# A change to a kernel

A Trainium2 kernel in raw Bass. Each change is traced through the code before it is run; then its result is given, and at the end why.

## The inputs

From the reference program:

~~~python
kernel_name = 'mk_xattn_seq_d1_seqx_r4_ac4c1b'
_drawn_inputs = setup_inputs
def setup_inputs(seed: int=0):
    np.random.seed(seed)
    _w = jnp.asarray
    def _rec_inputs():
        import jax
        import jax.numpy as jnp
        _rk = jax.random.key(seed)
        x = -0.0002928 + 1 * jax.random.normal(jax.random.fold_in(_rk, 1), (8, 256, 256), jnp.float32)
        _lenS = 256 - jax.random.randint(jax.random.fold_in(_rk, 7), (8,), 0, max(1, 256 // 4) + 1, jnp.int32)
        _lenS2 = 256 - jax.random.randint(jax.random.fold_in(_rk, 8), (8,), 0, max(1, 256 // 4) + 1, jnp.int32)
        _ctx_768P = jax.random.normal(jax.random.fold_in(_rk, 11), (8, 16, 192), jnp.float32)
        _ctx_768c = jax.random.dirichlet(jax.random.fold_in(_rk, 511), 0.3 * jnp.ones((16,), jnp.float32), (8, 256))
        _ctx_768t = jnp.einsum('bsk,bkd->bsd', _ctx_768c, _ctx_768P)
        _ctx_768t = _ctx_768t * jax.lax.rsqrt(jnp.mean(jnp.square(_ctx_768t)) + 1e-12) * 0.953939
        ctx_768 = 2.09791e-05 + 1.00001 * (_ctx_768t + 0.3 * jax.random.normal(jax.random.fold_in(_rk, 611), (8, 256, 192), jnp.float32))
        return (x, ctx_768)
    x, ctx_768 = _rec_inputs()
    def _L0_xattn_setup():
        import jax, jax.numpy as jnp
        import numpy as np
        D_Q, D_CTX, N_HEADS, HEAD_DIM = (256, 192, 16, 64)
        INNER = N_HEADS * HEAD_DIM
        EPS = 1e-05
        def _layernorm(x, gamma, beta):
            mu = jnp.mean(x, axis=-1, keepdims=True)
            var = jnp.var(x, axis=-1, keepdims=True)
            return (x - mu) * jax.lax.rsqrt(var + EPS) * gamma + beta
        key = jax.random.key(seed)
        ks = jax.random.split(key, 8)
        B, NQ, NC = (4, 256, 256)
        s_q = 1.0 / np.sqrt(D_Q)
        s_c = 1.0 / np.sqrt(D_CTX)
        s_i = 1.0 / np.sqrt(INNER)
        return {'x': jax.random.normal(ks[0], (B, NQ, D_Q), jnp.float32), 'context': jax.random.normal(ks[1], (B, NC, D_CTX), jnp.float32), 'Wq': jax.random.normal(ks[2], (D_Q, INNER), jnp.float32) * s_q, 'Wk': jax.random.normal(ks[3], (D_CTX, INNER), jnp.float32) * s_c, 'Wv': jax.random.normal(ks[4], (D_CTX, INNER), jnp.float32) * s_c, 'Wo': jax.random.normal(ks[5], (INNER, D_Q), jnp.float32) * s_i, 'bo': jnp.zeros((D_Q,), jnp.float32), 'gamma': jnp.ones((D_Q,), jnp.float32), 'beta': jnp.zeros((D_Q,), jnp.float32)}
    _L0_xattn_all = _L0_xattn_setup()
    _L0_xattn_in = {k: v for k, v in _L0_xattn_all.items() if k in ('Wq', 'Wk', 'Wv', 'Wo', 'bo', 'gamma', 'beta')}
    del _L0_xattn_all
    return {'x': x, 'ctx_768': ctx_768, 'L0_xattn_Wq': _L0_xattn_in['Wq'], 'L0_xattn_Wk': _L0_xattn_in['Wk'], 'L0_xattn_Wv': _L0_xattn_in['Wv'], 'L0_xattn_Wo': _L0_xattn_in['Wo'], 'L0_xattn_bo': _L0_xattn_in['bo'], 'L0_xattn_gamma': _L0_xattn_in['gamma'], 'L0_xattn_beta': _L0_xattn_in['beta']}
def setup_inputs(seed=0):
    import zlib
    import numpy as np
    out = dict(_drawn_inputs(seed))
    spreads = {'L0_xattn_bo': (0.0, 0.1), 'L0_xattn_gamma': (1.0, 0.2), 'L0_xattn_beta': (0.0, 0.309)}
    factors = {}
    for name, (base, spread) in spreads.items():
        noise = np.random.default_rng([zlib.crc32(name.encode()), seed]).standard_normal(out[name].shape)
        drawn = base * np.exp(spread * noise) if base else spread * noise
        out[name] = jnp.asarray(drawn.astype(out[name].dtype))
    for name, factor in factors.items():
        out[name] = (out[name] * factor).astype(out[name].dtype)
    return out
~~~

## The kernel

This version passes the check below. Parts that the changes do not touch are left out, as marked.

~~~python
import concourse.bass as bass
from concourse import mybir
from contextlib import ExitStack
def cross_attention_block(nc, x, ctx_in, w_q, w_k, w_v, w_o, b_o, gamma, beta, out):
    fp32 = mybir.dt.float32
    fp32r = mybir.dt.float32r
    ALU = mybir.AluOpType
    ACT = mybir.ActivationFunctionType
    AX = mybir.AxisListType.X
    P = 128
    SEQS, ROWS, D = x.shape
    D_CTX = ctx_in.shape[2]
    INNER = w_q.shape[1]
    HEAD = 64
    HALF = P // 2
    PAIRS = INNER // P
    RT = ROWS // P
    DT = D // P
    EPS = 1e-5
    SCALE = HEAD ** -0.5
    GROUP = 4
    BATCH = 2
    HEADS = 2 * BATCH
    PER_SEQ = PAIRS // BATCH
    STEPS = SEQS * PER_SEQ
    LOOP_STEPS, LOOPS = 2 * PER_SEQ, 3
    LAST = STEPS + 2
    CT = 3
    CREST = D_CTX - P
# ... lines 30 to 32 left out
    K0, Q0, V0, O0, TILES = 0, 2, 4, 6, 8
    QUART, PIECE = INNER // 4, INNER // 2
    QK_TILES = (K0, K0 + 1, Q0, Q0 + 1)
    def quarter(n):
        return [(i, n * QUART, (n + 1) * QUART) for i in QK_TILES]
    PIECES = quarter(0) + quarter(1) + [(i, 0, PIECE) for i in (V0, V0 + 1)]
    PIECES += quarter(2) + [(O0, 0, PIECE)] + [(i, PIECE, INNER) for i in (V0, V0 + 1)]
    PIECES += quarter(3) + [(O0, PIECE, INNER), (O0 + 1, 0, PIECE), (O0 + 1, PIECE, INNER)]
    FOR_K = {0: 2, 2: 6, 4: 12, 6: 19}
    FOR_Q = {0: 4, 2: 8, 4: 14, 6: 21}
    FOR_V = {0: 10, 1: 17}
    FOR_O = {0: 15, 1: 22, 2: 23, 3: 24}
    LO_VECTOR = (0, 4, 5, 8, 9, 13, 16)
    LO_POOL = (1, 2, 3, 6, 7, 10, 11, 12, 14, 15, 17, 18, 19, 20, 21, 22, 23)
    WARM = 6
    with ExitStack() as ctx:
        def sb(name, shape, dt=fp32):
            return ctx.enter_context(nc.sbuf_tensor(name, shape, dt))
        def bank(name):
            return ctx.enter_context(nc.psum_tensor(name, [P, 512], fp32))
        def sem(name):
            return ctx.enter_context(nc.semaphore(name))
        w_raw = sb("w_raw", [P, TILES, INNER])
        w_hi = sb("w_hi", [P, TILES, INNER], fp32r)
        w_lo = sb("w_lo", [P, TILES, INNER], fp32r)
# ... lines 58 to 71 left out
        h_hi = sb("h_hi", [P, 2, DT, ROWS], fp32r)
        h_lo = sb("h_lo", [P, 2, DT, ROWS], fp32r)
        c_t = sb("c_t", [P, 2, CT, ROWS], fp32r)
        qk_hi = sb("qk_hi", [P, BATCH, 2, ROWS], fp32r)
        qk_lo = sb("qk_lo", [P, BATCH, 2, ROWS], fp32r)
        v_sb = sb("v_sb", [P, 2, RT, GROUP * P])
        neg_max = sb("neg_max", [P, HEADS, RT])
# ... lines 79 to 89 left out
        w1_ps = bank("w1_ps")
        def qk_banks(u):
            return (mix_ps, o_ps) if u == 0 else (w0_ps, w1_ps)
        def context_bank(b):
            return {0: st_ps[0], 1: o_ps}.get(b, w1_ps)
        w_in = [sem(f"w_in{i}") for i in range(len(PIECES))]
        x_loaded = [sem("x_loaded0"), sem("x_loaded1")]
        c_loaded = [sem("c_loaded0"), sem("c_loaded1")]
# ... lines 98 to 108 left out
        x_norm_ready = sem("x_norm_ready")
        x_bias_ready = sem("x_bias_ready")
        x_turned = sem("x_turned")
        c_turned = sem("c_turned")
        h_full_ready = sem("h_full_ready")
# ... lines 114 to 116 left out
        h_lo_ready = sem("h_lo_ready")
        c_hi_ready = sem("c_hi_ready")
        c_lo_ready = sem("c_lo_ready")
        projected = sem("projected")
        qk_hi_ready = sem("qk_hi_ready")
        qk_lo_ready = sem("qk_lo_ready")
        v_made = sem("v_made")
        v_ready = sem("v_ready")
# ... lines 125 to 128 left out
        scaled = sem("scaled")
        turned = sem("turned")
        prob_t_ready = [sem("prob_t_ready_even"), sem("prob_t_ready_odd")]
        mixed = sem("mixed")
        mix_hi_ready = sem("mix_hi_ready")
        mix_lo_ready = sem("mix_lo_ready")
        o_added = sem("o_added")
        y_part = sem("y_part")
        y_ready = sem("y_ready")
        y_free = [sem("y_free0"), sem("y_free1")]
        block = ctx.enter_context(nc.Block())
        def of_seq(u, offset, first=0):
            b, rest = divmod(u - offset, PER_SEQ)
            return b if rest == 0 and first <= b < SEQS else None
        def walk(engine, step, first):
            for u in range(-1, first):
                step(u, lambda n: 0)
            with engine.Fori(0, LOOPS) as turn:
                for u in range(first, first + LOOP_STEPS):
                    step(u, lambda n: turn * n)
            for u in range(first + LOOP_STEPS * LOOPS, LAST):
                step(u, lambda n: 0)
        def before(n, pieces):
            return sum(1 for piece in pieces if piece < n)
        def high_ready(engine, n):
            engine.wait_ge(w_hi_ready, n)
        def low_ready(engine, n):
            engine.wait_ge(w_lo_ready, before(n, LO_VECTOR))
            engine.wait_ge(w_lo_pool_ready, before(n, LO_POOL))
        LOAD, STATS, TURN_C, NORM, SPLIT_C, SPLIT_H, PUT = -5, -4, -4, -3, -3, -2, PER_SEQ + 1
        @block.sync
        def _(sp):
            def number(n):
                return n if isinstance(n, int) else sp.snap(n)
            def load_weight(n):
                i, c0, c1 = PIECES[n]
                dst = w_raw[:, i, c0:c1]
                if i in (Q0, Q0 + 1):
                    sp.dma_start(dst, w_q[(i - Q0) * P:(i - Q0 + 1) * P, c0:c1])\
                        .then_inc(w_in[n], 16)
                elif i < O0:
                    w = w_k if i < Q0 else w_v
                    if i in (K0, V0):
                        sp.dma_start(dst, w[0:P, c0:c1]).then_inc(w_in[n], 16)
                    else:
                        for half in range(2):
                            sp.dma_start(w_raw[half * HALF:(half + 1) * HALF, i, c0:c1],
                                         w[P:D_CTX, c0:c1]).then_inc(w_in[n], 16)
                else:
                    first = ((i - O0) * GROUP + c0 // D) * P
                    rows = w_o[first:first + (c1 - c0) // D * P, :]
                    sp.dma_start(dst.rearrange("p (g n) -> p g n", n=D),
                                 rows.rearrange("(g p) n -> p g n", p=P)).then_inc(w_in[n], 16)
            def load_x(b, sequence):
                sp.dma_start(x_in[:, b % 2, :, :], x_v[sequence]).then_inc(x_loaded[b % 2], 16)
            def load_c(b, sequence):
                sp.dma_start(c_in[:, b % 2, :, :], c_v[sequence]).then_inc(c_loaded[b % 2], 16)
            load_x(0, 0)
            for n in range(0, 10):
                load_weight(n)
            load_x(1, 1)
            load_c(1, 1)
            for n in range(10, len(PIECES)):
                load_weight(n)
            def step(u, turns):
                b = of_seq(u, LOAD, 2)
                if b is not None:
                    sequence, used = number(b + turns(2)), number(b - 1 + turns(2))
                    sp.wait_ge(x_norm_ready, used)
                    sp.wait_ge(x_bias_ready, used)
                    load_x(b, sequence)
                    sp.wait_ge(c_turned, used)
                    load_c(b, sequence)
                b = of_seq(u, PUT)
                if u == LAST - 1:
                    sp.wait_ge(y_ready, SEQS)
                    sp.dma_start(y_v[SEQS - 1, :, 0, :], y_sb[:, b % 2, 0, :])\
                        .then_inc(y_free[b % 2], 16)
                elif b is not None:
                    sequence, added = number(b + turns(2)), number(b + 1 + turns(2))
                    sp.wait_ge(y_ready, added)
                    sp.dma_start(y_v[sequence], y_sb[:, b % 2, :, :]).then_inc(y_free[b % 2], 16)
            walk(sp, step, 3)
            sp.wait_ge(y_free[0], 16 * (SEQS // 2 + 1))
            sp.wait_ge(y_free[1], 16 * (SEQS // 2 + 2))
        @block.gpsimd
        def _(pool):
# ... lines 216 to 225 left out
            def weight_lo(n):
                i, c0, c1 = PIECES[n]
                pool.wait_ge(w_hi_ready, n + 1)
                nc.gpsimd.tensor_tensor(w_lo[:, i, c0:c1], w_raw[:, i, c0:c1],
                                        w_hi[:, i, c0:c1].bitcast(fp32), ALU.subtract)\
                    .then_inc(w_lo_pool_ready, 1)
            def deviation(b):
                pool.wait_ge(var_ready, b + 1)
                nc.gpsimd.tensor_tensor(rstd[:, :], var_eps[:, :], neg_half[:, :], ALU.pow)\
                    .then_inc(rstd_ready, 1)
            def bias(b):
                for r in range(RT):
                    last = nc.gpsimd.tensor_tensor(x_bias[:, b % 2, r, :], x_in[:, b % 2, r, :],
                                                   bo_b[:, :], ALU.add)
                last.then_inc(x_bias_ready, 1)
# ... lines 241 to 244 left out
            def hidden_lo(b):
                pool.wait_ge(h_hi_ready, DT * b)
                for d in range(DT):
                    nc.gpsimd.tensor_tensor(h_lo[:, b % 2, d, :], h_full[:, d, :],
                                            h_hi[:, b % 2, d, :].bitcast(fp32),
                                            ALU.subtract).then_inc(h_lo_ready, 1)
            def step(u, turns):
                if u == 1:
                    weight_lo(14)
                b = of_seq(u, NORM, 1)
                if b is not None:
                    deviation(b)
                if 0 <= u < STEPS:
                    for e in range(HEADS):
                        pool.wait_ge(inv_ready, HEADS * u + e + 1)
                        for r in range(RT):
                            last = nc.gpsimd.tensor_scalar(prob[:, e, r, :], prob[:, e, r, :],
                                                           inv[:, e, r:r + 1], SCALE,
                                                           ALU.mult, ALU.mult)
                        last.then_inc(scaled, 1)
                        if e == 1 and u in (1, 2):
                            weight_lo({1: 15, 2: 21}[u])
                for n in {0: (10, 11, 12), 1: (17, 18, 19, 20), 3: (23,)}.get(u, ()):
                    weight_lo(n)
                b = of_seq(u, SPLIT_H, 1)
                if b is not None:
                    hidden_lo(b)
                if u == 2:
                    weight_lo(22)
                    pool.wait_ge(bo_in, 16)
                    bias(0)
                if b is not None:
                    if b >= 2:
                        pool.wait_ge(y_ready, b - 1)
                    pool.wait_ge(x_norm_ready, b + 1)
                    bias(b)
# ... lines 281 to 283 left out
        def _(act):
            act.dma_start(c_in[:, 0, :, :], c_v[0]).then_inc(c_loaded[0], 16)
            def weight_hi(n):
                i, c0, c1 = PIECES[n]
                act.wait_ge(w_in[n], 32 if i in (K0 + 1, V0 + 1) else 16)
                nc.scalar.activation(w_hi[:, i, c0:c1], w_raw[:, i, c0:c1], ACT.Copy)\
                    .then_inc(w_hi_ready, 1)
            def context_hi(b, ps):
                nc.scalar.activation(c_t[:, b % 2, 0, :], ps[:, 0:ROWS], ACT.Copy)
                nc.scalar.activation(c_t[HALF:P, b % 2, 1, :], ps[HALF:P, ROWS:2 * ROWS], ACT.Copy)\
                    .then_inc(c_hi_ready, 1)
            def hidden(b, ps):
                for d in range(DT):
                    last = nc.scalar.activation(h_full[:, d, :], ps[:, d * ROWS:(d + 1) * ROWS],
                                                ACT.Identity, bias=beta_c[:, d:d + 1],
                                                scale=gamma_c[:, d:d + 1])
                    last.then_inc(h_full_ready, 1)
            weight_hi(0)
            act.wait_ge(c_turned, 1)
            context_hi(0, st_ps[0])
            for n in (1, 2, 3):
# ... lines 305 to 315 left out
            def step(u, turns):
                def values_out(n, ps):
                    act.wait_ge(v_made, n + 1 + turns(8))
                    nc.scalar.activation(v_sb[:, n // RT % 2, n % RT, :], ps[:, :], ACT.Copy)\
                        .then_inc(v_ready, 1)
                if 2 <= u < STEPS:
                    values_out(u, w0_ps)
                b = of_seq(u, SPLIT_C, 1)
                if b is not None:
                    act.wait_ge(c_turned, b + 1 + turns(2))
                    context_hi(b, context_bank(b))
                b = of_seq(u, SPLIT_H, 1)
                if b is not None:
                    act.wait_ge(h_lo_ready, DT * b + turns(4))
                    act.wait_ge(x_turned, b + 1 + turns(2))
                    hidden(b, w1_ps)
                def probabilities(e):
                    if 0 <= u < STEPS:
                        act.wait_ge(max_ready, HEADS * u + e + 1 + turns(32))
                        for r in range(RT):
                            last = nc.scalar.activation(prob[:, e, r, :],
                                                        st_ps[e][:, r * ROWS:(r + 1) * ROWS],
                                                        ACT.Exp, bias=neg_max[:, e, r:r + 1],
                                                        accum_out=sums[:, e, r:r + 1])
                        last.then_inc(prob_ready, 1)
                def keys_hi(a):
                    t = BATCH * u + BATCH + a
                    if t < BATCH * STEPS:
                        act.wait_ge(projected, t + 1 + turns(16))
                        nc.scalar.activation(qk_hi[:, a, :, :].rearrange("p a b -> p (a b)"),
                                             qk_banks(u)[a][:, :], ACT.Copy)\
                            .then_inc(qk_hi_ready, 1)
# ... lines 348 to 376 left out
                    values_out(1, w1_ps)
                if u == 1:
                    weight_hi(16)
                if 0 <= u < STEPS:
                    if u >= 1:
                        act.wait_ge(mixed, u + turns(8))
                    for e in range(0, HEADS, 2):
                        act.wait_ge(turned, HEADS * u + e + 1 + turns(32))
                        nc.scalar.activation(prob_t[:, e, :, :].rearrange("p a b -> p (a b)"),
                                             st_ps[e][:, :], ACT.Copy)\
                            .then_inc(prob_t_ready[0], 1)
                        if u == 0 and e == 0:
                            weight_hi(12)
# ... lines 390 to 396 left out
        def _(dve):
            for k in range(2):
                nc.vector.memset(y_sb[:, k, :, :], 0.0).then_inc(y_free[k], 16)
            def weight_lo(n):
                i, c0, c1 = PIECES[n]
                dve.wait_ge(w_hi_ready, n + 1)
                nc.vector.tensor_tensor(w_lo[:, i, c0:c1], w_raw[:, i, c0:c1],
                                        w_hi[:, i, c0:c1].bitcast(fp32), ALU.subtract)\
                    .then_inc(w_lo_ready, 1)
            def statistics(b, turns):
                k = b % 2
                dve.wait_ge(x_loaded[k], 16 * (b // 2 + 1) + turns(16))
                for r in range(RT):
                    last = nc.vector.bn_stats(bn[:, r, :], x_in[:, k, r, :])
                last.then_inc(stats_done, 1)
                dve.wait_ge(stats_done, b + 1 + turns(2))
                nc.vector.memset(var_eps[:, :], 0.0)
                for r in range(RT):
                    last = nc.vector.bn_aggr(mean_var[:, r, :], bn[:, r, :])
                last.then_inc(aggr_done, 1)
                dve.wait_ge(aggr_done, b + 1 + turns(2))
                nc.vector.tensor_scalar(var_eps[:, :], mean_var[:, :, 1], EPS, None, ALU.add)\
                    .then_inc(var_ready, 1)
            def norm(b, turns):
                dve.wait_ge(rstd_ready, b + 1 + turns(2))
                for r in range(RT):
                    last = nc.vector.tensor_scalar(x_norm[:, r, :], x_in[:, b % 2, r, :],
                                                   mean_var[:, r, 0:1], rstd[:, r:r + 1],
                                                   ALU.subtract, ALU.mult)
                last.then_inc(x_norm_ready, 1)
            def context_lo(b, ps, turns):
                dve.wait_ge(c_hi_ready, b + 1 + turns(2))
                nc.vector.tensor_tensor(c_t[:, b % 2, 2, :], ps[:, 0:ROWS],
                                        c_t[:, b % 2, 0, :].bitcast(fp32), ALU.subtract)
                nc.vector.tensor_tensor(c_t[0:HALF, b % 2, 1, :], ps[HALF:P, ROWS:2 * ROWS],
                                        c_t[HALF:P, b % 2, 1, :].bitcast(fp32), ALU.subtract)\
                    .then_inc(c_lo_ready, 1)
# ... lines 434 to 450 left out
            def step(u, turns):
# ... lines 452 to 475 left out
                def maximum(e):
                    if 0 <= u < STEPS:
                        dve.wait_ge(scores_made, HEADS * u + e + 1 + turns(32))
                        nc.vector.tensor_reduce(neg_max[:, e, :],
                                                st_ps[e][:, :].rearrange("p (r j) -> p r j", r=RT),
                                                AX, ALU.max, negate=True).then_inc(max_ready, 1)
                def inverse(e):
                    if 0 <= u < STEPS:
                        dve.wait_ge(prob_ready, HEADS * u + e + 1 + turns(32))
                        nc.vector.reciprocal(inv[:, e, :], sums[:, e, :]).then_inc(inv_ready, 1)
                def keys_lo(a):
                    t = BATCH * u + BATCH + a
                    if t < BATCH * STEPS:
                        dve.wait_ge(qk_hi_ready, t + 1 + turns(16))
                        nc.vector.tensor_tensor(qk_lo[:, a, :, :].rearrange("p a b -> p (a b)"),
                                                qk_banks(u)[a][:, :],
                                                qk_hi[:, a, :, :].rearrange("p a b -> p (a b)")
                                                .bitcast(fp32), ALU.subtract)\
                            .then_inc(qk_lo_ready, 1)
                maximum(0)
                maximum(1)
                b = of_seq(u, SPLIT_C, 1)
                if b is not None:
                    context_lo(b, context_bank(b), turns)
                maximum(2)
                inverse(0)
                maximum(3)
# ... lines 503 to 527 left out
                if b is not None:
                    for d in range(DT):
                        dve.wait_ge(h_full_ready, DT * b + d + turns(4))
                        nc.vector.tensor_copy(h_hi[:, b % 2, d, :], h_full[:, d, :])\
                            .then_inc(h_hi_ready, 1)
                b = of_seq(u, NORM, 1)
                if b == 1:
                    norm(1, turns)
                keys_lo(1)
                if u == 0:
                    statistics(1, turns)
                if u == 1:
                    weight_lo(16)
                if b is not None and b >= 2:
                    dve.wait_ge(x_turned, b + turns(2))
                    norm(b, turns)
                if 0 <= u < STEPS:
                    if u >= 1:
                        dve.wait_ge(mixed, u + turns(8))
                    for e in range(1, HEADS, 2):
                        dve.wait_ge(turned, HEADS * u + e + 1 + turns(32))
                        nc.vector.tensor_copy(prob_t[:, e, :, :].rearrange("p a b -> p (a b)"),
                                              st_ps[e][:, :]).then_inc(prob_t_ready[1], 1)
                        if u == 0 and e == 1:
                            weight_lo(13)
                b = of_seq(u, STATS, 2)
                if b is not None:
                    statistics(b, turns)
            walk(dve, step, 3)
        @block.tensor
        def _(pe):
            def context_products(first):
                tiles = ((0, 0), (1, 1), (0, 2))
                return [(w_hi, first + i, k) for i, k in tiles] + \
                       [(w_lo, first + i, k) for i, k in tiles[:2]]
            def keep_warm(times):
                for _ in range(times):
                    nc.tensor.transpose(o_ps[:, 0:P], ident[:, :], ident[:, :])
            def turn_c(b, ps):
                for d, first in enumerate((0, D_CTX - P)):
                    for r in range(RT):
                        last = nc.tensor.transpose(
                            ps[:, d * ROWS + r * P:d * ROWS + (r + 1) * P],
                            c_in[:, b % 2, r, first:first + P], ident[:, :])
                last.then_inc(c_turned, 1)
            def turn_x(banks, apart):
                for d in range(DT):
                    for r in range(RT):
                        last = nc.tensor.transpose(
                            banks[d][:, d * apart + r * P:d * apart + (r + 1) * P],
                            x_norm[:, r, d * P:(d + 1) * P], ident[:, :])
                last.then_inc(x_turned, 1)
            def scores(u, turns):
                for a in range(BATCH):
                    pe.wait_ge(qk_lo_ready, BATCH * u + a + 1 + turns(16))
                    if u >= 1:
                        for h in range(2):
                            pe.wait_ge(prob_t_ready[h], BATCH * (u - 1) + a + 1 + turns(16))
                    passes = ((qk_hi, qk_hi), (qk_hi, qk_lo), (qk_lo, qk_hi))
                    for r in range(RT):
                        for n, (q, key) in enumerate(passes):
                            for h in range(2):
                                own = slice(h * HALF, (h + 1) * HALF)
                                last = nc.tensor.matmul(
                                    st_ps[2 * a + h][:, r * ROWS:(r + 1) * ROWS],
                                    q[own, a, 1, r * P:(r + 1) * P], key[own, a, 0, :],
                                    start=n == 0, stop=n == len(passes) - 1)
                                if r == RT - 1 and n == len(passes) - 1:
                                    last.then_inc(scores_made, 1)
            def mix(w, turns):
                pe.wait_ge(v_ready, RT * (w // RT) + RT + turns(8))
                if w >= 1:
                    pe.wait_ge(mix_lo_ready, w + turns(8))
                for a in range(BATCH):
                    for h in range(2):
                        pe.wait_ge(prob_t_ready[h], BATCH * w + a + 1 + turns(16))
                    p = (BATCH * w + a) % GROUP
                    own_bank = w == STEPS - 1 and a == 1
                    ps, first = (w0_ps, 0) if own_bank else (mix_ps, a * ROWS)
                    for j in range(RT):
                        for h in range(2):
                            last = nc.tensor.matmul(
                                ps[h * HALF:(h + 1) * HALF, first:first + ROWS],
                                v_sb[:, w // RT % 2, j, p * P + h * HALF:p * P + (h + 1) * HALF],
                                prob_t[:, 2 * a + h, j, :], start=j == 0, stop=j == RT - 1,
                                skip_group_check=True)
                    if w == STEPS - 1 or a == BATCH - 1:
                        last.then_inc(mixed, 1)
            def keys(t, a, turns, parts=(0, 1)):
                b, p = divmod(t, PAIRS)
                ps = qk_banks(t // BATCH - 1)[a]
                cols = slice(p * P, (p + 1) * P)
                if p == 0:
                    pe.wait_ge(c_lo_ready, b + 1 + turns(2))
                passes = context_products(K0)
                for part in parts:
                    if t in FOR_K:
                        (high_ready, low_ready)[part](pe, FOR_K[t])
                    for w, i, k in (passes[:CT], passes[CT:])[part]:
                        nc.tensor.matmul(ps[:, 0:ROWS], w[:, i, cols], c_t[:, b % 2, k, :],
                                         start=w is w_hi and i == K0 and k == 0,
                                         stop=w is w_lo and i == K0 + 1, skip_group_check=True)
            def queries(t, a, turns):
                b, p = divmod(t, PAIRS)
                ps = qk_banks(t // BATCH - 1)[a]
                cols = slice(p * P, (p + 1) * P)
                if t in FOR_Q:
                    high_ready(pe, FOR_Q[t])
                if t == 0:
                    pe.wait_ge(h_hi_first, 1)
                    pe.wait_ge(h_second, 2)
                elif p == 0:
                    pe.wait_ge(h_lo_ready, DT * b + DT + turns(4))
                for n, (w, h) in enumerate(((w_hi, h_hi), (w_lo, h_hi), (w_hi, h_lo))):
                    if n == 1 and t in FOR_Q:
                        low_ready(pe, FOR_Q[t])
                    if n == 2 and t == 0:
                        pe.wait_ge(h_lo_ready, DT)
                    for d in range(DT):
                        last = nc.tensor.matmul(ps[:, ROWS:2 * ROWS],
                                                w[:, Q0 + d, cols], h[:, b % 2, d, :],
                                                start=n == 0 and d == 0,
                                                stop=n == 2 and d == DT - 1, skip_group_check=True)
                last.then_inc(projected, 1)
            def output(w, turns):
                b, s = divmod(w, PER_SEQ)
                if w in FOR_O:
                    high_ready(pe, FOR_O[w])
                    low_ready(pe, FOR_O[w])
                if s == 0 and b == 0:
                    pe.wait_ge(c_lo_ready, 2)
                elif s == 0:
                    pe.wait_ge(y_ready, b + turns(2))
                pe.wait_ge(mix_lo_ready, w + 1 + turns(8))
                for a in range(BATCH):
                    o, cols = divmod(BATCH * s + a, GROUP)
                    cols = slice(cols * D, (cols + 1) * D)
                    for r in range(RT):
                        passes = ((mix_hi, w_hi), (mix_lo, w_hi), (mix_hi, w_lo))
                        for n, (m, wt) in enumerate(passes):
                            last = nc.tensor.matmul(
                                o_ps[:, r * D:(r + 1) * D], m[:, a, r * P:(r + 1) * P],
                                wt[:, O0 + o, cols], start=s == 0 and a == 0 and n == 0 and r == 0,
                                stop=s == PER_SEQ - 1 and a == BATCH - 1 and n == 2,
                                skip_group_check=True)
                last.then_inc(o_added, 1)
            def last_output():
                for a in range(BATCH):
                    pe.wait_ge(mix_lo_ready, STEPS + a)
                    o, cols = divmod(PAIRS - BATCH + a, GROUP)
                    cols = slice(cols * D, (cols + 1) * D)
                    for r in range(RT):
                        passes = ((mix_hi, w_hi), (mix_lo, w_hi), (mix_hi, w_lo))
                        for n, (m, wt) in enumerate(passes):
                            last = nc.tensor.matmul(
                                (w1_ps, st_ps[0])[r][:, 0:D], m[:, a, r * P:(r + 1) * P],
                                wt[:, O0 + o, cols], start=a == 0 and n == 0,
                                stop=a == BATCH - 1 and n == 2, skip_group_check=True)
                        if a == BATCH - 1:
                            last.then_inc(o_added, 1)
            def turn(u, turns):
                for e in range(HEADS):
                    pe.wait_ge(scaled, HEADS * u + e + 1 + turns(32))
                    for r in range(RT):
                        for j in range(RT):
                            last = nc.tensor.transpose(
                                st_ps[e][:, j * ROWS + r * P:j * ROWS + (r + 1) * P],
                                prob[:, e, r, j * P:(j + 1) * P], ident[:, :])
                    last.then_inc(turned, 1)
            def values(n, turns):
                g, j = divmod(n, RT)
                b, half = divmod(g, 2)
                ps = w1_ps if n == 1 else w0_ps
                if j == 0 and g in FOR_V:
                    high_ready(pe, FOR_V[g])
                pe.wait_ge(qk_lo_ready, n + 1 if n < RT else BATCH * n + 1 + turns(16))
                passes = context_products(V0)
                for m, (w, i, k) in enumerate(passes):
                    if m == CT and j == 0 and g in FOR_V:
                        low_ready(pe, FOR_V[g])
                    last = nc.tensor.matmul(ps[:, :], c_t[:, b % 2, k, j * P:(j + 1) * P],
                                            w[:, i, half * PIECE:(half + 1) * PIECE],
                                            start=m == 0, stop=m == len(passes) - 1,
                                            skip_group_check=True)
                last.then_inc(v_made, 1)
            pe.wait_ge(consts_ready, 1)
            keep_warm(WARM)
            pe.wait_ge(c_loaded[0], 16)
            turn_c(0, st_ps[0])
            keep_warm(WARM)
            pe.wait_ge(x_norm_ready, 1)
            turn_x((st_ps[1], st_ps[2]), 0)
            for a in range(BATCH):
                keys(a, a, lambda n: 0)
            for a in range(BATCH):
                queries(a, a, lambda n: 0)
            for a in range(BATCH):
                keys(BATCH + a, a, lambda n: 0, parts=(0,))
            def step(u, turns):
                if 0 <= u < STEPS:
                    scores(u, turns)
                if 1 <= u <= STEPS:
                    mix(u - 1, turns)
                for a in range(BATCH):
                    t = BATCH * u + BATCH + a
                    if 0 <= u and t < BATCH * STEPS:
                        if a == 0 and u >= 1:
                            pe.wait_ge(v_ready, (1 if u == 1 else u + 1) + turns(8))
                        if a == 1 and u == 1:
                            pe.wait_ge(v_ready, RT)
                        elif a == 1 and u >= 2:
                            b = of_seq(u, SPLIT_C, 2)
                            if b is not None:
                                pe.wait_ge(c_lo_ready, b + 1 + turns(2))
                            b = of_seq(u, SPLIT_H, 1)
                            if b is not None:
                                pe.wait_ge(h_full_ready, DT * b + 1 + turns(4))
                            pe.wait_ge(qk_lo_ready, t - 1 + turns(16))
                        keys(t, a, turns, parts=(1,) if u == 0 else (0, 1))
                        queries(t, a, turns)
                if 1 <= u < STEPS:
                    output(u - 1, turns)
                if u == STEPS:
                    last_output()
                if u == 0:
                    values(0, turns)
                    values(1, turns)
                if 0 <= u < STEPS:
                    turn(u, turns)
                if 1 <= u < STEPS - 1:
                    values(u + 1, turns)
                b = of_seq(u, TURN_C, 1)
                if b is not None:
                    pe.wait_ge(c_loaded[b % 2], 16 * (b // 2 + 1) + turns(16))
                    pe.wait_ge(qk_lo_ready, BATCH * u + HEADS + turns(16))
                    turn_c(b, context_bank(b))
                b = of_seq(u, NORM, 1)
                if b is not None:
                    pe.wait_ge(x_norm_ready, b + 1 + turns(2))
                    pe.wait_ge(qk_lo_ready, BATCH * u + HEADS + turns(16))
                    turn_x((w1_ps, w1_ps), ROWS)
            walk(pe, step, 2)
_INS = ["x", "ctx_768", "L0_xattn_Wq", "L0_xattn_Wk", "L0_xattn_Wv", "L0_xattn_Wo", "L0_xattn_bo",
        "L0_xattn_gamma", "L0_xattn_beta"]
_OUTS = [((8, 256, 256), "float32")]
def kernel(**inputs):
# ... lines 774 to 779 left out
    for name in _INS:
        a = _np.ascontiguousarray(inputs[name])
        arrays[f"in_{name}_dram"] = a
        args.append(nc.dram_tensor(f"in_{name}_dram", a.shape, _mybir.dt.from_np(a.dtype), kind="ExternalInput").ap())
    for i, (shape, dtype) in enumerate(_OUTS):
        dt = _mybir.dt.from_np(_np.dtype(dtype))
        args.append(nc.dram_tensor(f"out_{i}_dram", shape, dt, kind="ExternalOutput").ap())
# ... lines 787 to 790 left out
~~~

## The check

Each version is built for the chip and then run in the instruction-level simulator with its race detector on. The run must end, and the outputs must be finite and agree with the reference within bounds. A version can fail by a data race, a semaphore race, a deadlock, NaN or inf, wrong values, a read of memory that it has not written, or a refusal by the build. The simulator fills memory that was never written with NaN and refuses most reads of bytes that still belong to an earlier tile.

## Change 1, to the kernel above

~~~diff
--- before.py
+++ after.py
@@ -72,6 +72,7 @@
         h_hi = sb("h_hi", [P, 2, DT, ROWS], fp32r)
         h_lo = sb("h_lo", [P, 2, DT, ROWS], fp32r)
         c_t = sb("c_t", [P, 2, CT, ROWS], fp32r)
+        c_rest = sb("c_rest", [HALF, 2, ROWS], fp32r)
         qk_hi = sb("qk_hi", [P, BATCH, 2, ROWS], fp32r)
         qk_lo = sb("qk_lo", [P, BATCH, 2, ROWS], fp32r)
         v_sb = sb("v_sb", [P, 2, RT, GROUP * P])
@@ -117,6 +118,7 @@
         h_lo_ready = sem("h_lo_ready")
         c_hi_ready = sem("c_hi_ready")
         c_lo_ready = sem("c_lo_ready")
+        c_rest_ready = sem("c_rest_ready")
         projected = sem("projected")
         qk_hi_ready = sem("qk_hi_ready")
         qk_lo_ready = sem("qk_lo_ready")
@@ -155,7 +157,7 @@
         def low_ready(engine, n):
             engine.wait_ge(w_lo_ready, before(n, LO_VECTOR))
             engine.wait_ge(w_lo_pool_ready, before(n, LO_POOL))
-        LOAD, STATS, TURN_C, NORM, SPLIT_C, SPLIT_H, PUT = -5, -4, -4, -3, -3, -2, PER_SEQ + 1
+        LOAD, STATS, TURN_C, TURN_X, SPLIT_H, PUT = -5, -5, -4, -3, -2, PER_SEQ + 1
         @block.sync
         def _(sp):
             def number(n):
@@ -251,7 +253,7 @@
             def step(u, turns):
                 if u == 1:
                     weight_lo(14)
-                b = of_seq(u, NORM, 1)
+                b = 1 if u == 1 else of_seq(u, TURN_C, 2)
                 if b is not None:
                     deviation(b)
                 if 0 <= u < STEPS:
@@ -292,6 +294,8 @@
                 nc.scalar.activation(c_t[:, b % 2, 0, :], ps[:, 0:ROWS], ACT.Copy)
                 nc.scalar.activation(c_t[HALF:P, b % 2, 1, :], ps[HALF:P, ROWS:2 * ROWS], ACT.Copy)\
                     .then_inc(c_hi_ready, 1)
+                nc.scalar.activation(c_rest[:, b % 2, :], ps[HALF:P, ROWS:2 * ROWS], ACT.Copy)\
+                    .then_inc(c_rest_ready, 1)
             def hidden(b, ps):
                 for d in range(DT):
                     last = nc.scalar.activation(h_full[:, d, :], ps[:, d * ROWS:(d + 1) * ROWS],
@@ -320,15 +324,9 @@
                         .then_inc(v_ready, 1)
                 if 2 <= u < STEPS:
                     values_out(u, w0_ps)
-                b = of_seq(u, SPLIT_C, 1)
-                if b is not None:
-                    act.wait_ge(c_turned, b + 1 + turns(2))
-                    context_hi(b, context_bank(b))
-                b = of_seq(u, SPLIT_H, 1)
-                if b is not None:
-                    act.wait_ge(h_lo_ready, DT * b + turns(4))
-                    act.wait_ge(x_turned, b + 1 + turns(2))
-                    hidden(b, w1_ps)
+                if u == 1:
+                    act.wait_ge(c_turned, 2)
+                    context_hi(1, context_bank(1))
                 def probabilities(e):
                     if 0 <= u < STEPS:
                         act.wait_ge(max_ready, HEADS * u + e + 1 + turns(32))
@@ -377,6 +375,15 @@
                     values_out(1, w1_ps)
                 if u == 1:
                     weight_hi(16)
+                b = of_seq(u, TURN_C, 2)
+                if b is not None:
+                    act.wait_ge(c_turned, b + 1 + turns(2))
+                    context_hi(b, context_bank(b))
+                b = of_seq(u, TURN_X, 1)
+                if b is not None:
+                    act.wait_ge(h_lo_ready, DT * b + turns(4))
+                    act.wait_ge(x_turned, b + 1 + turns(2))
+                    hidden(b, w1_ps)
                 if 0 <= u < STEPS:
                     if u >= 1:
                         act.wait_ge(mixed, u + turns(8))
@@ -494,9 +501,8 @@
                             .then_inc(qk_lo_ready, 1)
                 maximum(0)
                 maximum(1)
-                b = of_seq(u, SPLIT_C, 1)
-                if b is not None:
-                    context_lo(b, context_bank(b), turns)
+                if u == 1:
+                    context_lo(1, context_bank(1), turns)
                 maximum(2)
                 inverse(0)
                 maximum(3)
@@ -530,17 +536,16 @@
                         dve.wait_ge(h_full_ready, DT * b + d + turns(4))
                         nc.vector.tensor_copy(h_hi[:, b % 2, d, :], h_full[:, d, :])\
                             .then_inc(h_hi_ready, 1)
-                b = of_seq(u, NORM, 1)
-                if b == 1:
+                if u == 1:
                     norm(1, turns)
                 keys_lo(1)
                 if u == 0:
                     statistics(1, turns)
                 if u == 1:
                     weight_lo(16)
-                if b is not None and b >= 2:
-                    dve.wait_ge(x_turned, b + turns(2))
-                    norm(b, turns)
+                b = of_seq(u, TURN_C, 2)
+                if b is not None:
+                    context_lo(b, context_bank(b), turns)
                 if 0 <= u < STEPS:
                     if u >= 1:
                         dve.wait_ge(mixed, u + turns(8))
@@ -550,6 +555,10 @@
                                               st_ps[e][:, :]).then_inc(prob_t_ready[1], 1)
                         if u == 0 and e == 1:
                             weight_lo(13)
+                b = of_seq(u, TURN_C, 2)
+                if b is not None:
+                    dve.wait_ge(x_turned, b + turns(2))
+                    norm(b, turns)
                 b = of_seq(u, STATS, 2)
                 if b is not None:
                     statistics(b, turns)
@@ -577,12 +586,12 @@
                             banks[d][:, d * apart + r * P:d * apart + (r + 1) * P],
                             x_norm[:, r, d * P:(d + 1) * P], ident[:, :])
                 last.then_inc(x_turned, 1)
-            def scores(u, turns):
+            def scores(u):
                 for a in range(BATCH):
-                    pe.wait_ge(qk_lo_ready, BATCH * u + a + 1 + turns(16))
+                    pe.wait_ge(qk_lo_ready, BATCH * u + a + 1)
                     if u >= 1:
                         for h in range(2):
-                            pe.wait_ge(prob_t_ready[h], BATCH * (u - 1) + a + 1 + turns(16))
+                            pe.wait_ge(prob_t_ready[h], BATCH * (u - 1) + a + 1)
                     passes = ((qk_hi, qk_hi), (qk_hi, qk_lo), (qk_lo, qk_hi))
                     for r in range(RT):
                         for n, (q, key) in enumerate(passes):
@@ -594,13 +603,13 @@
                                     start=n == 0, stop=n == len(passes) - 1)
                                 if r == RT - 1 and n == len(passes) - 1:
                                     last.then_inc(scores_made, 1)
-            def mix(w, turns):
-                pe.wait_ge(v_ready, RT * (w // RT) + RT + turns(8))
+            def mix(w):
+                pe.wait_ge(v_ready, RT * (w // RT) + RT)
                 if w >= 1:
-                    pe.wait_ge(mix_lo_ready, w + turns(8))
+                    pe.wait_ge(mix_lo_ready, w)
                 for a in range(BATCH):
                     for h in range(2):
-                        pe.wait_ge(prob_t_ready[h], BATCH * w + a + 1 + turns(16))
+                        pe.wait_ge(prob_t_ready[h], BATCH * w + a + 1)
                     p = (BATCH * w + a) % GROUP
                     own_bank = w == STEPS - 1 and a == 1
                     ps, first = (w0_ps, 0) if own_bank else (mix_ps, a * ROWS)
@@ -613,21 +622,48 @@
                                 skip_group_check=True)
                     if w == STEPS - 1 or a == BATCH - 1:
                         last.then_inc(mixed, 1)
-            def keys(t, a, turns, parts=(0, 1)):
+            def keys(t, a, parts=(0, 1)):
                 b, p = divmod(t, PAIRS)
                 ps = qk_banks(t // BATCH - 1)[a]
                 cols = slice(p * P, (p + 1) * P)
-                if p == 0:
-                    pe.wait_ge(c_lo_ready, b + 1 + turns(2))
+                shared = t >= 2 * BATCH
                 passes = context_products(K0)
+                if shared:
+                    passes = passes[:-1]
+                elif t == 0:
+                    pe.wait_ge(c_lo_ready, 1)
                 for part in parts:
                     if t in FOR_K:
                         (high_ready, low_ready)[part](pe, FOR_K[t])
                     for w, i, k in (passes[:CT], passes[CT:])[part]:
                         nc.tensor.matmul(ps[:, 0:ROWS], w[:, i, cols], c_t[:, b % 2, k, :],
-                                         start=w is w_hi and i == K0 and k == 0,
-                                         stop=w is w_lo and i == K0 + 1, skip_group_check=True)
-            def queries(t, a, turns):
+                                         start=not shared and w is w_hi and i == K0 and k == 0,
+                                         stop=w is passes[-1][0] and i == passes[-1][1],
+                                         skip_group_check=True)
+            def keys_rest(u):
+                b, p = divmod(BATCH * (u + 1), PAIRS)
+                pe.wait_ge(v_ready, 1 if u == 1 else u + 1)
+                if u == 1:
+                    pe.wait_ge(v_ready, RT)
+                seq = of_seq(u - 1, TURN_C, 2)
+                if seq is not None:
+                    pe.wait_ge(c_lo_ready, seq + 1)
+                seq = of_seq(u - 1, TURN_X, 1)
+                if seq is not None:
+                    pe.wait_ge(h_full_ready, DT * seq + DT)
+                pe.wait_ge(qk_lo_ready, BATCH * (u + 1))
+                if p == 0:
+                    pe.wait_ge(c_lo_ready, b + 1)
+                    pe.wait_ge(c_rest_ready, b + 1)
+                if BATCH * (u + 1) in FOR_K:
+                    low_ready(pe, FOR_K[BATCH * (u + 1)])
+                high = (c_rest[:, b % 2, :], c_t[HALF:P, b % 2, 1, :])
+                for a in range(BATCH):
+                    own = slice(a * HALF, (a + 1) * HALF)
+                    nc.tensor.matmul(qk_banks(u)[a][:, 0:ROWS],
+                                     w_lo[own, K0 + 1, (p + a) * P:(p + a + 1) * P], high[a],
+                                     start=True, stop=False, skip_group_check=True)
+            def queries(t, a):
                 b, p = divmod(t, PAIRS)
                 ps = qk_banks(t // BATCH - 1)[a]
                 cols = slice(p * P, (p + 1) * P)
@@ -637,7 +673,7 @@
                     pe.wait_ge(h_hi_first, 1)
                     pe.wait_ge(h_second, 2)
                 elif p == 0:
-                    pe.wait_ge(h_lo_ready, DT * b + DT + turns(4))
+                    pe.wait_ge(h_lo_ready, DT * b + DT)
                 for n, (w, h) in enumerate(((w_hi, h_hi), (w_lo, h_hi), (w_hi, h_lo))):
                     if n == 1 and t in FOR_Q:
                         low_ready(pe, FOR_Q[t])
@@ -649,7 +685,7 @@
                                                 start=n == 0 and d == 0,
                                                 stop=n == 2 and d == DT - 1, skip_group_check=True)
                 last.then_inc(projected, 1)
-            def output(w, turns):
+            def output(w):
                 b, s = divmod(w, PER_SEQ)
                 if w in FOR_O:
                     high_ready(pe, FOR_O[w])
@@ -657,8 +693,8 @@
                 if s == 0 and b == 0:
                     pe.wait_ge(c_lo_ready, 2)
                 elif s == 0:
-                    pe.wait_ge(y_ready, b + turns(2))
-                pe.wait_ge(mix_lo_ready, w + 1 + turns(8))
+                    pe.wait_ge(y_ready, b)
+                pe.wait_ge(mix_lo_ready, w + 1)
                 for a in range(BATCH):
                     o, cols = divmod(BATCH * s + a, GROUP)
                     cols = slice(cols * D, (cols + 1) * D)
@@ -685,22 +721,22 @@
                                 stop=a == BATCH - 1 and n == 2, skip_group_check=True)
                         if a == BATCH - 1:
                             last.then_inc(o_added, 1)
-            def turn(u, turns):
+            def turn(u):
                 for e in range(HEADS):
-                    pe.wait_ge(scaled, HEADS * u + e + 1 + turns(32))
+                    pe.wait_ge(scaled, HEADS * u + e + 1)
                     for r in range(RT):
                         for j in range(RT):
                             last = nc.tensor.transpose(
                                 st_ps[e][:, j * ROWS + r * P:j * ROWS + (r + 1) * P],
                                 prob[:, e, r, j * P:(j + 1) * P], ident[:, :])
                     last.then_inc(turned, 1)
-            def values(n, turns):
+            def values(n):
                 g, j = divmod(n, RT)
                 b, half = divmod(g, 2)
                 ps = w1_ps if n == 1 else w0_ps
                 if j == 0 and g in FOR_V:
                     high_ready(pe, FOR_V[g])
-                pe.wait_ge(qk_lo_ready, n + 1 if n < RT else BATCH * n + 1 + turns(16))
+                pe.wait_ge(qk_lo_ready, n + 1 if n < RT else BATCH * n + 1)
                 passes = context_products(V0)
                 for m, (w, i, k) in enumerate(passes):
                     if m == CT and j == 0 and g in FOR_V:
@@ -718,55 +754,50 @@
             pe.wait_ge(x_norm_ready, 1)
             turn_x((st_ps[1], st_ps[2]), 0)
             for a in range(BATCH):
-                keys(a, a, lambda n: 0)
+                keys(a, a)
             for a in range(BATCH):
-                queries(a, a, lambda n: 0)
+                queries(a, a)
             for a in range(BATCH):
-                keys(BATCH + a, a, lambda n: 0, parts=(0,))
-            def step(u, turns):
+                keys(BATCH + a, a, parts=(0,))
+            def step(u):
                 if 0 <= u < STEPS:
-                    scores(u, turns)
+                    scores(u)
+                if 1 <= u < STEPS - 1:
+                    keys_rest(u)
                 if 1 <= u <= STEPS:
-                    mix(u - 1, turns)
+                    mix(u - 1)
                 for a in range(BATCH):
                     t = BATCH * u + BATCH + a
                     if 0 <= u and t < BATCH * STEPS:
-                        if a == 0 and u >= 1:
-                            pe.wait_ge(v_ready, (1 if u == 1 else u + 1) + turns(8))
-                        if a == 1 and u == 1:
-                            pe.wait_ge(v_ready, RT)
-                        elif a == 1 and u >= 2:
-                            b = of_seq(u, SPLIT_C, 2)
-                            if b is not None:
-                                pe.wait_ge(c_lo_ready, b + 1 + turns(2))
-                            b = of_seq(u, SPLIT_H, 1)
-                            if b is not None:
-                                pe.wait_ge(h_full_ready, DT * b + 1 + turns(4))
-                            pe.wait_ge(qk_lo_ready, t - 1 + turns(16))
-                        keys(t, a, turns, parts=(1,) if u == 0 else (0, 1))
-                        queries(t, a, turns)
+                        keys(t, a, parts=(1,) if u == 0 else (0, 1))
+                        queries(t, a)
                 if 1 <= u < STEPS:
-                    output(u - 1, turns)
+                    output(u - 1)
                 if u == STEPS:
                     last_output()
                 if u == 0:
-                    values(0, turns)
-                    values(1, turns)
+                    values(0)
+                    values(1)
+                b = of_seq(u, TURN_C, 2)
+                if b is not None:
+                    pe.wait_ge(c_loaded[b % 2], 16 * (b // 2 + 1))
+                    pe.wait_ge(qk_lo_ready, BATCH * u + HEADS)
+                    turn_c(b, context_bank(b))
+                b = of_seq(u, TURN_X, 1)
+                if b is not None:
+                    pe.wait_ge(x_norm_ready, b + 1)
+                    pe.wait_ge(qk_lo_ready, BATCH * u + HEADS)
+                    turn_x((w1_ps, w1_ps), ROWS)
                 if 0 <= u < STEPS:
-                    turn(u, turns)
+                    turn(u)
                 if 1 <= u < STEPS - 1:
-                    values(u + 1, turns)
-                b = of_seq(u, TURN_C, 1)
-                if b is not None:
-                    pe.wait_ge(c_loaded[b % 2], 16 * (b // 2 + 1) + turns(16))
-                    pe.wait_ge(qk_lo_ready, BATCH * u + HEADS + turns(16))
-                    turn_c(b, context_bank(b))
-                b = of_seq(u, NORM, 1)
-                if b is not None:
-                    pe.wait_ge(x_norm_ready, b + 1 + turns(2))
-                    pe.wait_ge(qk_lo_ready, BATCH * u + HEADS + turns(16))
-                    turn_x((w1_ps, w1_ps), ROWS)
-            walk(pe, step, 2)
+                    values(u + 1)
+                if u == 0:
+                    pe.wait_ge(c_loaded[1], 16)
+                    pe.wait_ge(qk_lo_ready, HEADS)
+                    turn_c(1, context_bank(1))
+            for u in range(-1, LAST):
+                step(u)
 _INS = ["x", "ctx_768", "L0_xattn_Wq", "L0_xattn_Wk", "L0_xattn_Wv", "L0_xattn_Wo", "L0_xattn_bo",
         "L0_xattn_gamma", "L0_xattn_beta"]
 _OUTS = [((8, 256, 256), "float32")]
~~~

### Trace

1. The hunks, in the diff's order.
 - `c_rest`, a new SBUF tile [64, 2, 256] fp32r; `c_rest_ready`, a new semaphore.
 - Offsets: STATS goes from -4 to -5, `TURN_X = -3` is added, and NORM and SPLIT_C go.
 - Pool: `deviation` runs at u=1 for b=1, and at TURN_C for b>=2.
 - ACT: `context_hi` gains a third activation, PSUM to `c_rest`. The b=1 context split stays at the head of u=1; later ones, and all of `hidden`, move to just before the even `prob_t` copies, at TURN_C and TURN_X.
 - DVE: `context_lo` and `norm` move in the same way, and `norm` for b>=2 now follows the odd `prob_t` copies.
 - PE: `turns` is dropped and the loop unrolled. `keys` gives up its last product to the new `keys_rest(u)` (banks w0_ps, w1_ps), which also takes over the waits that stood in `step`. `turn_c` and `turn_x` move ahead of `turn`.

2. Constants: SEQS=8, PAIRS=8, BATCH=2, PER_SEQ=4, STEPS=32, DT=2, RT=2, LAST=34. DVE's walk with first=3 runs u=-1..2, then 3..10 three times, then 27..33. PE now runs u=-1..33 directly with absolute counts. `scores(10)` waits qk_lo_ready 21 and 22, which the old form also gave (u=2 in turn 1: 5+16). Dropping `turns` keeps the totals.

3. Does STATS=-5 still fit? (u+5)/4=b gives b=2 at u=3, b=3 at u=7, and b=7 at u=23, which is u=7 in turn 2. At u=27 b would be 8, which `of_seq` rejects. `statistics(2)` waits x_loaded[0]>=32. SP's first LOAD, also u=3, needs x_norm_ready>=1 and x_bias_ready>=1. `bias(0)` is in Pool's u=2, which needs nothing from the end of DVE's u=3. For b=3 SP first passes its u=5 PUT on y_ready>=1. No cycle shows there.

4. Are `mean_var` and `rstd` safe? `statistics(2)` ends u=3 and `norm(2)` is in u=4; `statistics(3)` waits until u=7. `deviation(2)` waits var_ready>=3, an increment DVE issues after `norm(1)` at u=1, and the Trainium skill states that the VectorE queue is strict FIFO. Closed.

5. Is `keys_rest` a legal matmul pair? For a=0 both operands sit on partitions 0..63 (`w_lo[own, K0 + 1, ...]`, `c_rest`), for a=1 on 64..127. `load_weight` puts the remaining 64 rows of Wk in both halves of tile K0+1, so either half of w_lo holds the right rows. `c_rest` is the high part of `ps[HALF:P, ROWS:2 * ROWS]`, as is `c_t[HALF:P, b % 2, 1, :]`. The dropped product (w_lo tile K0+1 times k=1) also covered the low part of the context, so one lo·lo term disappears; it is small.

6. Does accumulation hold? `keys_rest` opens each bank with `start=True` on columns 0..255. The `keys` matmuls then have `start=not shared and ...` false, so they add where the bits are set. `queries` raises start later on columns 256..511, after the key products have landed. For u=0, t=2 and 3 are not shared (2*BATCH=4) and keep the old path. `keys_rest` covers u=1..30, hence t=4..63, exactly the shared ones. The sums are complete.

7. Who writes `c_rest` before its first read? `keys_rest(1)` has p=4 and b=0, so it does not wait on c_rest_ready. But it waits qk_lo_ready>=4, which follows qk_hi activations that ACT issues after the prologue's `context_hi(0, st_ps[0])`. ACT's queue is FIFO, so the bytes are there. At u=3, p=0 and b=1: c_rest_ready>=2 is waited for by name.

8. Is the extra PSUM read covered before the bank is reused? c_hi_ready fires before the `c_rest` activation, so c_lo_ready says nothing about that read. For b=2 (w1_ps, u=4), `scores(5)` waits prob_t_ready[0]>=10, from ACT copies issued after the context split, ahead of `keys_rest(5)`. For b=1 (o_ps), `output(0)` waits mix_lo_ready>=1; the mix split is left out (kernel, step).

9. The same early c_hi_ready lets DVE's `context_lo` read `ps[0:ROWS]` columns while ACT still reads `ps[HALF:P, ...]` of that bank. By the Trainium skill's PSUM page, two engines reading one bank and quadrant at once is a collision. Nothing orders this pair of reads. Whether the race detector reports read against read is not settled by the printed lines, so this stays a possible fault.

10. Now the waits in `keys_rest` at u=2. c part: of_seq(1, -4, 2) is None. Hidden part: of_seq(1, -3, 1) gives seq=1, so `pe.wait_ge(h_full_ready, DT * seq + DT)` asks for 4. The replaced line was `pe.wait_ge(h_full_ready, DT * b + 1 + turns(4))`, which asked for 3 at b=1. How many increments exist?

11. `hidden` increments h_full_ready once per d, two for each b>=1. The prologue's part is left out (kernel, lines 305 to 315), but two printed lines point to it. DVE waits `h_full_ready, DT * b + d + turns(4)` before it copies piece d: 2 for piece 0 and 3 for piece 1 when b=1. With a prologue count of 0 the wait for 3 would not be met by `hidden(1)`. With a count of 2 the wait for 2 would be met before piece 0 is written, so it would not guard that piece. So the prologue likely gives 1, and `hidden(1)` brings the count to 3. The old PE wait for 3 as "both pieces read out of w1_ps" agrees. No hunk changes the prologue or adds an increment.

12. Can a fourth increment come from elsewhere? The next `hidden` is b=2, at ACT's u=5, and it waits `x_turned, b + 1` = 3. x_turned reaches 3 only by `turn_x` for b=2 at PE's u=5. PE stands in `keys_rest(2)`, before `mix(1)` and everything later. ACT in u=2 will wait for `mixed` and `turned` that PE never produces. PE waits for ACT and ACT for PE: a cycle on every schedule.

13. Does anything stop earlier with certainty? At u=1, `keys_rest(1)` has seq None in both lookups (of_seq(0, -3, 1) does not divide) and v_ready>=2 is met by ACT's u=0. low_ready(12) needs Pool pieces 10 and 11, made at Pool's u=0. `turn_x(1)` waits x_norm_ready>=2 from DVE's `norm(1)`, which precedes any DVE wait on `turned` in u=1. So u=1 goes through.

14. Weighing: the wait for 4 with only 3 increments is met at u=2 on every schedule. The shared bank read of step 9 comes earlier in time but counts only if read against read is reported. The forecast is a hang, PE held in `keys_rest(2)` on h_full_ready.

Verdict before the run: it deadlocks (chance of passing: 6 in 100).

### Result

The version failed with a data race.

~~~text
PsumBankConflict: PSUM bank conflict (core 0): DVE READ(st0_ps) and the earlier Activation READ(st0_ps) both use PSUM bank 0, partitions 64-95, and nothing orders them: the earlier instruction is Activation instruction #5 and engine DVE is only synchronized with Activation instructions through #4.
Prior Instruction I-648 : ACT Activation out=[dt.float32r@c_rest_set:[[512, 64], [1, 256]]] in=[dt.float32@st0_ps_set+33024:[[512, 64], [1, 256]], 0, 1, 0] func=ActivationFunctionType.Copy  update:S[c_rest_ready]++1
Current Instruction I-1285 : DVE TensorTensor wait:S[c_hi_ready]>=1 out=[dt.float32r@c_t_set+512:[[1536, 128], [1, 256]]] in=[dt.float32@st0_ps_set:[[512, 128], [1, 256]], dt.float32@c_t_set:[[1536, 128], [1, 256]]] op=AluOpType.subtract 
~~~

## Trying a fix

Step 9 found it: I-648, Activation #5, signals c_rest_ready, while I-1285 waits only c_hi_ready>=1, through #4. Making `context_lo` wait on c_rest_ready orders every sequence. The wait of steps 10 to 12 for 4, against 3 increments, is mended too.

~~~diff
--- before.py
+++ after.py
@@ -433,5 +433,5 @@
                 last.then_inc(x_norm_ready, 1)
             def context_lo(b, ps, turns):
-                dve.wait_ge(c_hi_ready, b + 1 + turns(2))
+                dve.wait_ge(c_rest_ready, b + 1 + turns(2))
                 nc.vector.tensor_tensor(c_t[:, b % 2, 2, :], ps[:, 0:ROWS],
                                         c_t[:, b % 2, 0, :].bitcast(fp32), ALU.subtract)
@@ -651,5 +651,5 @@
                 seq = of_seq(u - 1, TURN_X, 1)
                 if seq is not None:
-                    pe.wait_ge(h_full_ready, DT * seq + DT)
+                    pe.wait_ge(h_full_ready, DT * seq + 1)
                 pe.wait_ge(qk_lo_ready, BATCH * (u + 1))
                 if p == 0:
~~~

ScalarE runs in order, so c_rest_ready>=b+1 covers all three activations of `context_hi`, and c_lo_ready then covers the bank for later TensorE writes. The second wait asks for 3 at u=2, which `hidden(1)` supplies if the left-out prologue gives one increment, as the printed waits suggest. The remaining risk is a left-out `weight_hi` that stands too late for the earlier low_ready in `keys_rest`, or the dropped product's rounding. Both look small. Chance of passing: 82 in 100.

The patched version passed the check.

The pass confirms that the pair is ordered and that the wait for 3 is met; the patched version was not run on a chip. It does not prove that the wait for 4 would have hung, since neither line was tested alone. The patch cures the race, giving up only the overlap of `context_lo` with the `c_rest` copy, which was the fault. `c_hi_ready` keeps its increment, with no printed wait left.

## Why change 1 failed

The Trainium skill's PSUM page decides the case: ScalarE and VectorE on one bank and quadrant collide, reads against reads and disjoint columns included. Before the change, the increment that releases `context_lo` sat on ScalarE's last read in `context_hi`, so its FIFO queue covered every read there.

The second wait has a rule of its own: a count above what can be issued before the waiting engine moves on is never reached.

On a chip an overlap raises `PSUM_COLLISION` and mostly returns wrong data, so harm is real there (not run).

The trace in hindsight. Step 9 had the exact pair and the missing order, then let it go: "Whether the race detector reports read against read is not settled by the printed lines, so this stays a possible fault." The page that the step cites does settle that such a pair breaks a rule, and the run shows that the detector reports it. The pair stands in the prologue, ahead of `step`, yet step 14 ranked it below a hang at u=2. Step 13 looked at waits alone: its "u=1 goes through" leaves out the same pair on `o_ps` at u=1. Step 1 is too broad on a point that decides nothing: `turn_c(1)` stays behind `turn` at u=0.

The hang of steps 10 to 12 rests on an inference about the left-out prologue, and the first run stopped before it. The patched version has `DT * seq + 1` there and passed, so 3 is a count that is reached; that 4 is not remains likely, as it was not run with the race cured.

To carry over. When a change adds a PSUM access after the instruction whose increment releases another engine onto that bank and quadrant, check that some wait still orders the other engine after the last access, for instance on an increment of that access or of a later compute instruction on the same in-order engine. Reads by ScalarE and VectorE of one bank and quadrant that overlap in time already collide, whatever the columns.
